# A change to a kernel

A Trainium2 kernel in raw Bass. Each change is traced through the code before it is run; then its result is given, and at the end why.

## The inputs

From the reference program:

~~~python
kernel_name = 'mk_early_fusion_d2_tok_img256_r4_790c99'
~~~

The reference program's inputs, by name, type and shape:

~~~text
x: float32 [64, 64, 64, 4]
txt: float32 [64, 32, 64]
L0_tok_W: float32 [128, 4]
L0_tok_b: float32 [128]
L0_attn_Win: float32 [64, 64]
L0_attn_bin_: float32 [64]
L0_attn_Wout: float32 [64, 64]
L0_attn_bout: float32 [64]
L0_attn_A: float32 [4, 64, 64]
L0_attn_Bm: float32 [4, 64, 64]
L0_attn_Cm: float32 [4, 64, 64]
L0_attn_Dm: float32 [4, 64, 64]
L0_ffn_gate_w: float32 [64, 16]
L0_ffn_gate_b: float32 [16]
L0_ffn_w1: float32 [16, 64, 128]
L0_ffn_b1: float32 [16, 128]
L0_ffn_w2: float32 [16, 128, 64]
L0_ffn_b2: float32 [16, 64]
L0_ffn_gamma: float32 [64]
L0_ffn_beta: float32 [64]
L1_attn_Wq: float32 [64, 512]
L1_attn_bq: float32 [512]
L1_attn_Wk: float32 [64, 512]
L1_attn_bk: float32 [512]
L1_attn_Wv: float32 [64, 512]
L1_attn_bv: float32 [512]
L1_attn_Wu: float32 [512, 64]
L1_attn_bu: float32 [64]
L1_ffn_U_i: float32 [64, 64]
L1_ffn_V_i: float32 [64, 64]
L1_ffn_b_i: float32 [64]
L1_ffn_U_f: float32 [64, 64]
L1_ffn_V_f: float32 [64, 64]
L1_ffn_b_f: float32 [64]
L1_ffn_U_c: float32 [64, 64]
L1_ffn_V_c: float32 [64, 64]
L1_ffn_b_c: float32 [64]
L1_ffn_U_o: float32 [64, 64]
L1_ffn_V_o: float32 [64, 64]
L1_ffn_b_o: float32 [64]
~~~

## The kernel

This version passes the check below. Parts that the changes do not touch are left out, as marked.

~~~python
from contextlib import ExitStack
import concourse.bass as bass
from concourse import mybir
F32 = mybir.dt.float32
F32R = mybir.dt.float32r
BF16 = mybir.dt.bfloat16
ALU = mybir.AluOpType
ACT = mybir.ActivationFunctionType
AX_X = mybir.AxisListType.X
def early_fusion(nc, x, txt, tok_W, tok_b, Win, bin_, Wout, bout, A, Bm, Cm, Dm,
                 gate_w, gate_b, w1, b1, w2, b2, gamma, beta,
                 Wq, bq, Wk, bk, Wv, bv, Wu, bu,
                 U_i, V_i, b_i, U_c, V_c, b_c, U_o, V_o, b_o, out):
    NB, TX, D, NF = x.shape
    TT = txt.shape[1]
    T = TX + TT
    NM = T // 2
    NK = NM // 2
    TOK = T * NB
    L = A.shape[0]
    HD = tok_W.shape[0]
    E, _, F = w1.shape
    NH = Wq.shape[1] // D
    NP = NH // 2
    EPS = 1e-5
    NEG = -1e30
    CH = 8
    NC = NM // CH
    KC = 4
    NJ = NK // KC
    QM = 4
    NQ = NM // QM
    RB = 32
# ... lines 34 to 38 left out
    with ExitStack() as ctx:
        def sb(name, shape, dt=F32):
            return ctx.enter_context(nc.sbuf_tensor(name, shape, dt))
# ... lines 42 to 44 left out
        X = sb("X", [128, NM, D])
        UT = sb("UT", [128, NK, 2, D])
        UF = sb("UF", [128, NK, 128])
# ... lines 48 to 51 left out
        XD = sb("XD", [128, TOK])
        EX = sb("EX", [128, 4096])
        LS = sb("LS", [128, 448])
        ident = sb("ident", [128, 128])
        identb = sb("identb", [128, 128], BF16)
# ... lines 57 to 70 left out
        BB = sb("BB", [D, L, 2, D])
        WB = sb("WB", [128, L, WBW + 1])
        scr = sb("scr", [128, 1])
        lnab = sb("lnab", [128, L, 2])
        Cx = sb("Cx", [128, T])
        st = sb("st", [128, 4, NM])
# ... lines 77 to 89 stand in the diff
        mask = sb("mask", [128, RB], BF16)
        maskT = sb("maskT", [128, NP, RB])
        valid = sb("valid", [128, 1])
        W3T = sb("W3T", [128, 3, NP, D])
# ... lines 94 to 102 left out
        sems = {}
        def S(name):
            if name not in sems:
                sems[name] = sem(name)
# ... lines 107 to 116 stand in the diff
        XF = XD[0:D + 1, :]
        CW = 1024
        Xcen, Xsqr, Xnrm = [t[:, 0:512].rearrange("p (m d) -> p m d", d=D) for t in (XC, Y2, Y1)]
        AO = XD
# ... lines 121 to 123 left out
        UTf = UT[:, :, :, :].rearrange("p k h d -> p (k h d)")
# ... lines 125 to 129 left out
        XT = UTf[:, 2048:2560].rearrange("p (n x d) -> p n x d", n=2, x=4)
        HN = NB // 2
# ... lines 132 to 136 left out
        HB = LS[:, 10 * HN:14 * HN].rearrange("p (a c) -> p a c", a=4)
# ... lines 138 to 210 left out
        def bank4(b):
            return PS[:, b, :].rearrange("p (k c) -> p k c", k=KC)
        def grant(eng, name, n):
            for _ in range(n):
                eng.nop().then_inc(S(name), 1)
        def XDp():
            return XD.rearrange("p (m a c) -> p m a c", a=2, c=128)
        def xs_pe(pe, lnp, after):
            for c in range(NC):
                pe.wait_ge(S("ln_o"), lnp * NC + c + 1)
                if c >= 2:
                    pe.wait_ge(S("xs_l"), 2 * (c - 1))
                for k in range(4):
                    last = pe.transpose(PS[:, 4 + c % 2, k * 128:k * 128 + 128],
                                        X[:, c * CH + 2 * k:c * CH + 2 * k + 2, :].rearrange("p m d -> p (m d)"), ident[:, :])
                last.then_inc(S("xs_tp"), 1)
                if c:
                    after(c - 1)
            after(NC - 1)
        def xs_act(act, after):
# ... lines 231 to 250 stand in the diff
                for v in range(1 << r):
                    n = GA >> r
                    UNITS.append((r, r * (NB // GA) + g, GA * g + n * v, n, RB * (r + 1), v == 0, v == (1 << r) - 1))
        JOBS = [0]
# ... lines 255 to 278 left out
        def _(sp):
# ... lines 280 to 282 left out
            for c in XFOLD:
                for s in range(2):
                    sp.dma_start(Xr[64 * s:64 * s + 64, c * CH:(c + 1) * CH, :],
                                 xv[s, :, c * CH:(c + 1) * CH, :]).then_inc(S("ld_x%d" % c), 16)
            tv = txt.rearrange("b (m s) d -> s b m d", s=2)
            for s in range(2):
                sp.dma_start(H[64 * s:64 * s + 64, TX // 2:NM, :], tv[s]).then_inc(S("ld_txt"), 16)
            sp.wait_ge(S("bds0"), 1)
            for s in range(2):
                r = slice(64 * s, 64 * s + 64)
                sp.dma_start(bds[r, 0, r], Win).then_inc(S("ld_bd"), 16)
                sp.dma_start(bds[r, 1:L + 1, r], Dm.rearrange("l o i -> o l i")).then_inc(S("ld_bd"), 16)
                sp.dma_start(bds[r, L + 1, r], Wout).then_inc(S("ld_bd"), 16)
            sp.dma_start(binr[:, :], bin_.rearrange("(a n) -> a n", a=1).to_broadcast([128, D])).then_inc(S("ld_bd"), 16)
            sp.dma_start(boutr[:, :], bout.rearrange("(a n) -> a n", a=1).to_broadcast([128, D])).then_inc(S("ld_bd"), 16)
            for s in range(2):
# ... lines 299 to 308 stand in the diff
            sp.dma_start(bus[0:D, 0:1], bu.rearrange("(p a) -> p a", a=1)).then_inc(S("ld_at"), 16)
            sp.dma_start(Wus[:, :, :], Wu.rearrange("(c p) o -> p c o", p=128)).then_inc(S("ld_at"), 16)
            for g, (u, v, b) in enumerate(((U_i, V_i, b_i), (U_c, V_c, b_c), (U_o, V_o, b_o))):
                sp.dma_start(U3[0:D, g, :], u).then_inc(S("ld_ls"), 16)
                sp.dma_start(U3[D:D + 1, g, :], b.rearrange("(a n) -> a n", a=1)).then_inc(S("ld_ls"), 16)
                for h in range(2):
# ... lines 315 to 320 stand in the diff
                for h in range(2):
                    sp.dma_start(ov[h, :, bass.ds(2 * i, 2), :], X[64 * h:64 * h + 64, bass.ds(2 * i, 2), :]).then_inc(S("st"), 16)
            sp.wait_ge(S("st"), 16 * 2 * (T // 4))
        @block.gpsimd
        def _(pool):
            done = {}
            def seq(ins, name):
                done[name] = done.get(name, 0) + 1
                ins.then_inc(S(name), 1)
                pool.wait_ge(S(name), done[name])
            seq(pool.memset(bds[:, :, :], 0.0), "bds0")
            seq(pool.memset(ident[:, :], 0.0), "id0")
            seq(pool.affine_select(out=ident[:, :], in_=ident[:, :], compare_op=ALU.not_equal, fill=1.0,
                               base=0, pattern=[[-1, 128]], channel_multiplier=1), "ident")
            seq(pool.memset(o128[:, :], 1.0 / HD), "cst")
            seq(pool.memset(cD[:, :], 1.0 / D), "cst")
            seq(pool.memset(mhalf[:, :], -0.5), "cst")
            seq(pool.memset(WB[:, :, :], 0.0), "cst")
            seq(pool.memset(lnab[:, :, 0], 1.0 / D), "cst")
            seq(pool.memset(lnab[:, :, 1], EPS), "cst")
# ... lines 341 to 351 stand in the diff
                r = slice(RB * h, RB * h + RB)
                seq(pool.affine_select(out=mask[r, :], in_=mask[r, :], compare_op=ALU.is_gt, fill=NEG, base=0,
                                   pattern=[[-1, RB]], channel_multiplier=1), "mask")
                seq(pool.affine_select(out=valid[r, :], in_=valid[r, :], compare_op=ALU.is_gt, fill=0.0, base=0,
                                   pattern=[[0, 1]], channel_multiplier=1), "mask")
            seq(pool.memset(maskT[:, :, :], 0.0), "mask")
            for h in range(128 // RB):
                r = slice(RB * h, RB * h + RB)
                seq(pool.affine_select(out=maskT[r, :, :], in_=maskT[r, :, :], compare_op=ALU.is_gt, fill=NEG, base=0,
                                   pattern=[[0, NP], [1, RB]], channel_multiplier=-1), "mask")
            seq(pool.memset(bus[D:128, :], 0.0), "bus0")
            for e in range(E):
                seq(pool.memset(rev[:, e:e + 1], float(E - e)), "rev")
            ln_pool(pool, 0, lambda c: halves(X)[:, c % (NC // 2) * CH:(c % (NC // 2) + 1) * CH, c // (NC // 2), :], order=FOLD)
            pool.wait_ge(S("ld_at"), 16 * 8)
# ... lines 367 to 378 stand in the diff
            with pool.Fori(0, L) as l:
                for j in range(NJ):
                    ssm_scale(pool, l, j)
            ln_pool(pool, 1, lambda c: X[:, c * CH:(c + 1) * CH, :])
            pool.wait_ge(S("ln_c"), 2 * NC)
            pool.tensor_tensor(H[:, :, :], H[:, :, :], bet[:, :].unsqueeze(1).to_broadcast([128, NM, D]), ALU.add).then_inc(S("hb"), 1)
            def power(j, r):
                pool.wait_ge(S("ln_v"), ln_no(j, r))
                pool.tensor_tensor(st[:, 3, ln_part(r)], st[:, 2, ln_part(r)], mhalf[:, 0:CH], ALU.pow).then_inc(S("ln_r"), 1)
            def settle(j, r):
                dst = (Ygam, Ynrm)[r]
                power(j, r)
                pool.wait_ge(S("ln_r"), ln_no(j, r))
                pool.tensor_tensor(dst, Ycen[:, r, :, :], st[:, 3, ln_part(r)].unsqueeze(2).to_broadcast([128, CH, D]),
                                   ALU.mult).then_inc(S("ln_o"), 1)
                if r == 0:
                    pool.wait_ge(S("ln_o"), ln_no(j, r))
                    pool.tensor_tensor(dst, dst, gam[:, :].unsqueeze(1).to_broadcast([128, CH, D]), ALU.mult).then_inc(S("f_g"), 1)
# ... lines 397 to 422 left out
        def _(act):
# ... lines 424 to 433 left out
            for i, c in enumerate(XFOLD):
                act.wait_ge(S("ld_x%d" % c), 32)
                act.activation(H[:, c * CH:(c + 1) * CH, :].rearrange("p m d -> p (m d)"), xcol(c, 0), ACT.Identity,
                               bias=wm[:, NF:NF + 1], scale=wm[:, 0:1]).then_inc(S("tok0"), 1)
# ... lines 438 to 445 left out
            with act.Fori(0, L) as l:
                act.activation(scr[:, :], mhalf[:, 0:1], ACT.Gelu)
                for w in range(NJ + 3):
# ... lines 449 to 457 left out
                    if 0 <= w - 3 < NJ:
                        j = w - 3
                        act.wait_ge(S("s_tp"), l * NJ + NJ + j + 1)
                        act.activation(UF[:, j * KC:(j + 1) * KC, :], bank4(4 + j % 2), ACT.Copy).then_inc(S("s_uf"), 1)
            ln_act(act, 1)
            def gates_exp(p):
                m = slice(*GPART[p])
                act.wait_ge(S("gchain"), gates_done(p, GEXP))
                act.activation(gs[:, 4, m], gs[:, 3, m], ACT.Exp).then_inc(S("g_exp"), 1)
            xs_act(act, lambda c: gates_exp(0) if c == 4 else None)
            act.wait_ge(S("p_mm"), 1)
            for h in range(2):
                act.activation(MMs[:, :, h, :], PS[:, 6 + h, 0:2 * D].rearrange("p (c d) -> p c d", d=D), ACT.Copy,
                               scale=D ** -0.5).then_inc(S("MMs"), 1)
# ... lines 472 to 479 stand in the diff
                act.wait_ge(S("ln_c"), ln_no(j, r))
                act.activation(Ysqr[:, r, :, :], Ycen[:, r, :, :], ACT.Square).then_inc(S("ln_q"), 1)
            def turned(j, a):
                if a == 0:
                    act.wait_ge(S("xs_tp"), NC + j + 1)
# ... lines 485 to 516 stand in the diff
                    act.wait_ge(S("a_s"), first_unit(G - 1))
                act.activation(Ub[G % 2][:, :, 2 * half, :], PS[:, 6, :].rearrange("p (b i) -> p b i", i=RB), ACT.Copy).then_inc(S("u_ev0"), 1)
            def z_out(u):
                r, G, b0, n, w = UNITS[u][0:5]
                o = b0 % GA
                for k in range(n // 4):
# ... lines 523 to 528 left out
                    act.activation(Zs[G % 2][:, o + k:o + n:n // 4, :], PS[:, 4, :].rearrange("p (x c) -> p x c", x=4),
                                   ACT.Copy).then_inc(S("z_ev0"), 1)
# ... lines 531 to 595 left out
        def _(dve):
# ... lines 597 to 633 left out
            dve.wait_ge(S("ld_bd"), 16 * 8)
            for j in range(NJ):
                dve.wait_ge(S("w_mm"), j + 1)
# ... lines 637 to 644 stand in the diff
                def back(j):
                    n = l * NJ + j + 1
                    sj = slice(j * KC * 2, (j + 1) * KC * 2)
                    dve.wait_ge(S("s_q"), n)
                    dve.tensor_reduce(st[:, 2, sj], Y2[:, j * 512:j * 512 + 512].rearrange("p (a d) -> p a d", d=D),
                                      AX_X, ALU.add).then_inc(S("s_v0"), 1)
                    dve.wait_ge(S("s_v0"), n)
                    dve.tensor_scalar(st[:, 2, sj], st[:, 2, sj], lnab[:, bass.ds(l, 1), 0], lnab[:, bass.ds(l, 1), 1],
                                      ALU.mult, ALU.add).then_inc(S("s_v"), 1)
# ... lines 654 to 670 left out
            for j in range(NJ):
                dve.wait_ge(S("o_mm"), j + 1)
                hv = view_km(H)[:, j * KC:(j + 1) * KC, :, :]
                dve.tensor_tensor(hv, PS[:, j % 3, :].rearrange("p (k h d) -> p k h d", h=2, d=D), hv, ALU.add).then_inc(S("o_h"), 1)
            ln_dve(dve, 1, H, lambda c: dve.wait_ge(S("o_h"), 2 * (c % (NC // 2)) + 2))
            def gate(p, k):
                a, b = GPART[p]
                n = b - a
                def tile(i):
                    return Y1[:, NM * E * i:NM * E * (i + 1)].rearrange("p (m e) -> p m e", e=E)[:, a:b, :]
                def stat(i):
                    return gs[:, i, a:b]
                def spread(i):
                    return stat(i).unsqueeze(2).to_broadcast([128, n, E])
# ... lines 685 to 691 stand in the diff
                    dve.wait_ge(S("g_exp"), p + 1)
                if p or k:
                    dve.wait_ge(S("gchain"), gates_done(p, k))
                if k == 0:
                    op = dve.tensor_tensor(LG.rearrange("p (q r) e -> p q r e", r=2), lps,
                                           gbr[:, :].unsqueeze(1).unsqueeze(1).to_broadcast([128, n // 2, 2, E]), ALU.add)
                elif k in (1, 7):
                    op = dve.tensor_reduce(stat(k // 7), LG, AX_X, ALU.max)
# ... lines 700 to 707 left out
                elif k == 6:
                    op = dve.scalar_tensor_tensor(LG, K1, -3e38, LG, ALU.mult, ALU.add)
                elif k == 12:
                    op = dve.tensor_tensor(stat(3), stat(1), stat(0), ALU.subtract)
                elif k == 13:
                    op = dve.tensor_scalar(stat(5), stat(4), 1.0, None, ALU.add)
                elif k == 14:
# ... lines 715 to 731 stand in the diff
                dve.wait_ge(S("wsc"), 1)
                for k in range(2):
                    t = slice(0, 2 * NP) if k == 0 else slice(2 * NP, 3 * NP)
                    dve.tensor_reduce(s3[:, t], PS[:, 6 + k, 0:(2 - k) * NP * D].rearrange("p (c d) -> p c d", d=D), AX_X, ALU.add).then_inc(S("s3"), 1)
                dve.wait_ge(S("s3"), 2)
                dve.scalar_tensor_tensor(s3[:, :], s3[:, :], -1.0 / D, b3[:, :, :].rearrange("p a c -> p (a c)"), ALU.mult, ALU.add).then_inc(S("s3"), 1)
                dve.wait_ge(S("s3"), 3)
                for k in range(2):
                    t = slice(0, 2) if k == 0 else slice(2, 3)
                    n = (2 - k) * NP
                    dve.tensor_tensor(W3T[:, t, :, :].rearrange("p a c d -> p (a c) d"), PS[:, 6 + k, 0:n * D].rearrange("p (c d) -> p c d", d=D),
                                      s3[:, 2 * NP * k:2 * NP * k + n].unsqueeze(2).to_broadcast([128, n, D]), ALU.add).then_inc(S("W3T"), 1)
            def first_gates(c):
# ... lines 745 to 756 stand in the diff
            def settle(j, k):
                def step(*ks):
                    return k in ks
                if step(0, 1, 2, 3):
                    q, odd = k // 2, k % 2
                    ps = PS[:, 7, :].rearrange("p (m a d) -> p m a d", a=2, d=D)[:, :, odd, :]
                    y = Ysum[:, q * QM:(q + 1) * QM, :]
                    if odd:
                        dve.wait_ge(S("mo_y"), 4 * j + k)
                        dve.tensor_tensor(y, ps, y, ALU.add).then_inc(S("mo_y"), 1)
                    else:
                        dve.wait_ge(S("mo_tp"), 2 * j + q + 1)
                        dve.tensor_tensor(y, ps, X[:, bass.ds(j * CH + q * QM, QM), :], ALU.add).then_inc(S("mo_y"), 1)
                if step(8):
                    dve.wait_ge(S("f_g"), j + 1)
                    h = H[:, bass.ds(j * CH, CH), :]
                    dve.tensor_tensor(h, h, Ygam, ALU.add).then_inc(S("f_h"), 1)
                    dve.wait_ge(S("f_h"), j + 1)
                r = 0 if k < 8 else 1
                src = H[:, bass.ds(j * CH, CH), :] if r else Ysum
                if step(4, 9):
                    if not r:
                        dve.wait_ge(S("mo_y"), 4 * j + 4)
                    dve.tensor_reduce(st[:, 0, ln_part(r)], src, AX_X, ALU.add).then_inc(S("ln_s"), 1)
                if step(5, 10):
                    dve.wait_ge(S("ln_s"), ln_no(j, r))
                    dve.scalar_tensor_tensor(Ycen[:, r, :, :], st[:, 0, ln_part(r)].unsqueeze(2).to_broadcast([128, CH, D]), -1.0 / D,
                                             src, ALU.mult, ALU.add).then_inc(S("ln_c"), 1)
                if step(6, 11):
                    dve.wait_ge(S("ln_q"), ln_no(j, r))
                    dve.tensor_reduce(st[:, 2, ln_part(r)], Ysqr[:, r, :, :], AX_X, ALU.add).then_inc(S("ln_v0"), 1)
                if step(7, 12):
                    dve.wait_ge(S("ln_v0"), ln_no(j, r))
                    dve.tensor_scalar(st[:, 2, ln_part(r)], st[:, 2, ln_part(r)], 1.0 / D, EPS, ALU.mult, ALU.add).then_inc(S("ln_v"), 1)
                if step(13, 14):
                    a = k - 13
                    r = slice(64 * a, 64 * a + 64)
                    dve.wait_ge(S("xs_h"), 2 * (NC + j) + a + 1)
# ... lines 795 to 818 stand in the diff
                dve.wait_ge(S("a_u"), 4 * G + 2 * half + 2)
                if G >= 2:
                    dve.wait_ge(S("a_s"), first_unit(G - 1))
# ... lines 822 to 947 left out
        def _(pe):
# ... lines 949 to 986 left out
            def normalised(j):
# ... lines 988 to 990 left out
                for k in range(KC):
                    mm = pe.transpose(PS[:, 4 + j % 2, k * 128:k * 128 + 128], xk[:, j * KC + k, :, :].rearrange("p h d -> p (h d)"), ident[:, :])
                mm.then_inc(S("w_tp"), 1)
            def win(j):
# ... lines 995 to 997 left out
                for k in range(KC):
                    mm = pe.matmul(PS[:, j % 3, k * 128:k * 128 + 128], UF[:, j * KC + k, :], bdt[:, 0, :], start=True, stop=True)
                mm.then_inc(S("w_mm"), 1)
            def toeplitz(l, j):
                pe.wait_ge(S("s_uf"), l * NJ + j + 1)
                for tt in range(2 * KC * j, 2 * KC * (j + 1)):
                    o = T // 2 - 1 - tt
                    r = slice(64 * (tt % 2), 64 * (tt % 2) + 64)
                    mm = pe.matmul(PS[r, 6, 0:T], UF[:, tt // 2, r],
# ... lines 1007 to 1009 left out
            def du(l, j):
                if j >= 3:
                    pe.wait_ge(S("s_gelu"), l * NJ + j - 2)
                for k in range(KC):
                    mm = pe.matmul(PS[:, j % 3, k * 128:k * 128 + 128], UF[:, j * KC + k, :],
                                   bdt[:, l + 1, :], start=(k == 0), stop=False)
            def spread(j):
                c = Cx[:, :].rearrange("p (h k s) -> p s k h", h=2, s=2)
                for s in range(2):
                    r = slice(64 * s, 64 * s + 64)
                    mm = pe.matmul(PS[r, j % 3, :].rearrange("p (k h d) -> p k h d", h=2, d=D), ii[:, :].bitcast(F32),
                                   c[:, s, j * KC:(j + 1) * KC, :].unsqueeze(3).to_broadcast([128, KC, 2, D]), start=False, stop=True)
                mm.then_inc(S("s_du"), 1)
            def feature_major(j):
                for k in range(KC):
                    mm = pe.transpose(PS[:, 4 + j % 2, k * 128:k * 128 + 128], UT[:, j * KC + k, :, :].rearrange("p h d -> p (h d)"), ident[:, :])
# ... lines 1026 to 1035 left out
            for j in range(NJ):
# ... lines 1037 to 1041 left out
                feature_major(j)
                if j == 0:
                    pe.wait_ge(S("p_wb"), 2)
                else:
# ... lines 1046 to 1053 stand in the diff
            toeplitz(0, NJ - 1)
            for j in range(1, 3):
                du(0, j)
            def layer(l, last=False):
# ... lines 1058 to 1076 left out
            for j in range(NJ):
# ... lines 1078 to 1082 left out
                for k in range(KC):
                    last = pe.matmul(PS[:, j % 3, k * 128:k * 128 + 128], UF[:, j * KC + k, :], bdt[:, L + 1, :], start=True, stop=True)
                last.then_inc(S("o_mm"), 1)
            pe.wait_ge(S("ld_at"), 16 * 8)
            for k in range(3):
                for c in range(NP):
                    last = pe.transpose(PS[:, 6 + k // 2, (k % 2 * NP + c) * D:(k % 2 * NP + c + 1) * D],
                                        W3s[:, k, c * 128:(c + 1) * 128], ident[0:D, 0:D])
# ... lines 1091 to 1097 stand in the diff
                    r = slice(64 * (m % 2), 64 * (m % 2) + 64)
                    p = int(m >= GPART[1][0])
                    o = (m - GPART[p][0]) // 2 * E
                    last = pe.matmul(PS[:, 2 * p + m % 2, o:o + E], XD[r, m * 128:(m + 1) * 128],
                                     GWs[r, :], start=True, stop=True)
                last.then_inc(S("gt_mm"), 1)
            xs_pe(pe, 1, logits)
            pe.wait_ge(S("W3T"), 2)
            for c in range(NP):
                for h in range(2):
                    r = slice(64 * h, 64 * h + 64)
                    pe.matmul(PS[64 * (c % 2):64 * (c % 2) + 64, 6 + h, c // 2 * D:(c // 2 + 1) * D], W3T[r, 0, c, :], W3T[r, 1, c, :],
                              start=True, stop=True)
            for c in range(NP):
                for h in range(2):
                    r = slice(64 * h, 64 * h + 64)
                    last = pe.matmul(PS[r, 6 + h, (2 + c) * D:(3 + c) * D], W3T[r, 2, c, :], Wus[r, c, :], start=True, stop=True)
# ... lines 1115 to 1142 stand in the diff
                    pe.wait_ge(S("xs_l"), 2 * (NC + j))
                for k in range(QM):
                    last = pe.transpose(PS[:, 7, k * 128:(k + 1) * 128], MO[:, q * 512 + k * 128:q * 512 + (k + 1) * 128], ident[:, :])
                last.then_inc(S("mo_tp"), 1)
            def norm_out(j):
                pe.wait_ge(S("ln_o"), ln_no(j, 1))
                pe.wait_ge(S("mo_y"), 4 * j + 4)
                for k in range(4):
# ... lines 1151 to 1197 stand in the diff
                r, b0 = G // (NB // GA), G % (NB // GA) * GA
                pe.wait_ge(S("u_ev0"), nU)
                pe.wait_ge(S("u_ev1"), nU)
                pe.wait_ge(S("o_ev"), nO)
                pe.wait_ge(S("xt_ev"), nX)
                pe.wait_ge(S("xs_h"), 2 * NC + 4 * r + 4)
                pe.wait_ge(S("xs_l"), 2 * NC + 4 * r + 4)
# ... lines 1205 to 1208 left out
            def score(u):
# ... lines 1210 to 1214 left out
                if r == 0:
                    for x in range(4):
                        for k in range(4):
                            for a in range(2):
                                p = slice(64 * a, 64 * a + 64)
                                mm = pe.matmul(PS[RB * k:RB * k + RB, a, x * 128:(x + 1) * 128], XAb[p, b0 + 4 * x + k, 0:RB],
# ... lines 1221 to 1228 left out
                for a in range(2):
                    mm = pe.matmul(scores(UNITS[u])[:, a, :, RB * r:RB * r + RB], identb[:, :],
                                   mask[:, :].unsqueeze(1).to_broadcast([128, n, RB]), start=False, stop=True)
                mm.then_inc(S("a_s"), 1)
            def turn_s(u):
                pe.wait_ge(S("st_ev"), u + 1)
                for a in range(2):
                    for x in range(4):
                        mm = pe.transpose(PS[:, a, x * 128:(x + 1) * 128], Pb[u % 3][:, a, x * 128:(x + 1) * 128], ident[:, :])
                mm.then_inc(S("a_s"), 1)
            def turn_p(u):
                W = rows(UNITS[u])
# ... lines 1241 to 1243 left out
                for a in range(2):
                    for x in range(4):
                        mm = pe.transpose(PS[0:W, 2 + a, x * 128:(x + 1) * 128], Pb[u % 3][:, a, x * W:(x + 1) * W], ident[:, :])
                mm.then_inc(S("a_t"), 1)
            def turn_keys(u, nU):
# ... lines 1249 to 1252 left out
                for x in range(4):
                    for k in range(m):
                        mm = pe.matmul(PS[w * k:w * k + w, 7, x * D:(x + 1) * D], XAb[0:64, b0 + m * x + k, 0:w], ident[0:64, 0:64],
# ... lines 1256 to 1413 left out
~~~

## The check

Each version is built for the chip and then run in the instruction-level simulator with its race detector on. The run must end, and the outputs must be finite and agree with the reference within bounds. A version can fail by a data race, a semaphore race, a deadlock, NaN or inf, wrong values, a read of memory that it has not written, or a refusal by the build. The simulator fills memory that was never written with NaN and refuses most reads of bytes that still belong to an earlier tile.

## Change 1, to the kernel above

~~~diff
--- before.py
+++ after.py
@@ -77,13 +77,11 @@
         W1f = sb("W1f", [128, E, F])
         GWs = sb("GWs", [128, E])
         gbr = sb("gbr", [128, E])
-        b1s = sb("b1s", [E, F])
-        b1T = sb("b1T", [F, E])
+        gw0 = sb("gw0", [128, E])
+        zo = sb("zo", [128, 2])
         w2s = sb("w2s", [F, E, D])
-        b2f = sb("b2f", [3 * E, 2, D])
-        b2p = sb("b2p", [3 * E, 3, 2 * D], BF16)
         gs = sb("gs", [128, 8, NM])
-        sel = sb("sel", [64 + 3 * E, E, F], BF16)
+        gd = nc.dram_tensor("gd", [NC, E, CH * 128], F32)
         rev = sb("rev", [128, E])
         gam = sb("gam", [128, D])
         bet = sb("bet", [128, D])
@@ -107,10 +105,12 @@
             return sems[name]
         PS = ctx.enter_context(nc.psum_tensor("PS", [128, 8, 512], F32))
         W3s = XD[0:D, 0:3 * NH * D].rearrange("p (a c) -> p a c", a=3)
-        GPX = UT[:, :, :, :].rearrange("p k h d -> p (k h d)").bitcast(BF16)
-        GPT = GPX[:, 0:NM * 3 * E]
-        GP = UF[:, :, :].rearrange("p k c -> p (k c)").bitcast(BF16)
-        PSb = PS[:, :, :].bitcast(BF16)
+        G2 = UT[:, :, :, :].rearrange("p k h d -> p (k h d)")[:, 0:NC * 128].rearrange("p (c e m) -> p c e m", c=NC, e=E)
+        GT = EX[:, 0:NC * 128].rearrange("p (c t) -> p c t", c=NC)
+        b2d = EX[:, 2048:2560].rearrange("p (m d) -> p m d", m=CH)
+        W10 = EX[:, 0:E * F].rearrange("p (e f) -> p e f", e=E)
+        NS = 6
+        GB = UF[:, :, :].rearrange("p k c -> p (k c)").rearrange("p (n c) -> p n c", n=NS)
         MO = BIG[:, 0:2 * 512]
         Rb = Y2[:, 0:2048].rearrange("p (a c) -> p a c", a=4)
         Hb = XC[:, 0:2048].rearrange("p (a c) -> p a c", a=4)
@@ -231,20 +231,26 @@
             for c in range(NC):
                 act.wait_ge(S("xs_tp"), c + 1)
                 for a in range(2):
-                    act.activation(XDp()[0:64, 4 * c:4 * c + 4, a, :], bank4(4 + c % 2)[64 * a:64 * a + 64], ACT.Copy).then_inc(S("xs_h"), 1)
+                    if c + a == 0:
+                        act.wait_ge(S("zo"), 6)
+                    act.activation(XDp()[0:64, 4 * c:4 * c + 4, a, :], bank4(4 + c % 2)[64 * a:64 * a + 64], ACT.Identity,
+                                   bias=zo[0:64, 1:2], scale=zo[0:64, 0:1]).then_inc(S("xs_h"), 1)
                 after(c)
         def xs_dve(dve, after):
             for c in range(NC):
                 for a in range(2):
                     dve.wait_ge(S("xs_h"), 2 * c + a + 1)
-                    dve.tensor_copy(XDp()[64:128, 4 * c:4 * c + 4, a, :], bank4(4 + c % 2)[64 * a:64 * a + 64]).then_inc(S("xs_l"), 1)
+                    if c + a == 0:
+                        dve.wait_ge(S("zo"), 6)
+                    dve.tensor_scalar(XDp()[64:128, 4 * c:4 * c + 4, a, :], bank4(4 + c % 2)[64 * a:64 * a + 64], zo[64:128, 0:1], zo[64:128, 1:2],
+                                      ALU.mult, ALU.add).then_inc(S("xs_l"), 1)
                 after(c)
         GPART = ((0, 2 * CH), (2 * CH, NM))
-        GOPS, GEXP = 24, 13
+        GOPS, GEXP = 19, 13
         def gates_done(p, k):
             return GOPS * p + k
         def gate_bank(c):
-            return 2 + c if c < 2 else 7
+            return 4 + c % 2
         UNITS = []
         for r in range(NR):
             for g in range(NB // GA):
@@ -299,10 +305,12 @@
                 sp.dma_start(W1f[64 * s:64 * s + 64, :, :],
                              w1.rearrange("e h f -> h e f")).then_inc(S("ld_w1"), 16)
                 sp.dma_start(GWs[64 * s:64 * s + 64, :], gate_w).then_inc(S("ld_w1"), 16)
-            sp.dma_start(b1s[:, :], b1).then_inc(S("ld_moe"), 16)
+            sp.dma_start(W10, w1[:, 0, :].rearrange("(a e) f -> a e f", a=1).to_broadcast([128, E, F])).then_inc(S("ld_w1"), 16)
+            sp.dma_start(gw0[:, :], gate_w[0:1, :].to_broadcast([128, E])).then_inc(S("ld_w1"), 16)
             sp.dma_start(w2s[:, :, :], w2.rearrange("e f h -> f e h")).then_inc(S("ld_moe"), 16)
-            for g in range(3):
-                sp.dma_start(b2f[E * g:E * g + E, 0, :], b2).then_inc(S("ld_moe"), 16)
+            sp.wait_ge(S("b2z"), 1)
+            for m in range(CH):
+                sp.dma_start(b2d[m:128:CH, m, :], b2).then_inc(S("ld_moe"), 16)
             for k in range(3):
                 sp.dma_start(b3[:, k, :], (bq, bk, bv)[k].rearrange("(c p) -> p c", p=128), allow_slow_non_contiguous=True).then_inc(S("ld_at"), 16)
                 sp.dma_start(W3s[:, k, :], (Wq, Wk, Wv)[k]).then_inc(S("ld_at"), 16)
@@ -315,6 +323,30 @@
                     sp.dma_start(V3[64 * h:64 * h + 64, g, :], v).then_inc(S("ld_ls"), 16)
             for t, v, n in ((gbr, gate_b, E), (gam, gamma, D), (bet, beta, D)):
                 sp.dma_start(t[:, :], v.rearrange("(a n) -> a n", a=1).to_broadcast([128, n])).then_inc(S("ld_moe"), 16)
+            sp.wait_ge(S("w1c"), 2)
+            for h in range(2):
+                sp.dma_start(W1f[64 * h:64 * h + 1, :, :], b1.rearrange("(a e) f -> a e f", a=1)).then_inc(S("ld_b1"), 16)
+            def gates_write(c):
+                sp.wait_ge(S("g_t"), c + 1)
+                sp.dma_start(gd[c, :, :].rearrange("e t -> (e t)").rearrange("(p t) -> p t", p=128), GT[:, c, :]).then_inc(S("gdw"), 16)
+            def gates_spread(n):
+                if n >= NS:
+                    sp.wait_ge(S("m_x"), n - NS + 1)
+                q, p = n // (E // 2), n % (E // 2)
+                for h in range(2):
+                    sp.dma_start(GB[64 * h:64 * h + 64, n % NS, :],
+                                 gd[q // 2, 2 * p + h:2 * p + h + 1, q % 2 * 512:q % 2 * 512 + 512].to_broadcast([64, 512])).then_inc(S("gb%d" % (n % NS)), 16)
+            for n in range(NQ * E // 2):
+                if n == 0:
+                    gates_write(0)
+                    gates_write(1)
+                    sp.wait_ge(S("gdw"), 32)
+                if n == 22:
+                    for c in range(2, NC):
+                        gates_write(c)
+                if n == 2 * E:
+                    sp.wait_ge(S("gdw"), 16 * NC)
+                gates_spread(n)
             ov = out.rearrange("b (m s) d -> s b m d", s=2)
             with sp.Fori(0, T // 4) as i:
                 sp.wait_ge(S("l_out"), 2 * i + 2)
@@ -341,11 +373,11 @@
             seq(pool.memset(lnab[:, L - 1, 0:1], (1.0 + EPS) / D), "cst")
             seq(pool.memset(lnab[:, L - 1, 1:2], EPS * EPS), "cst")
             seq(pool.tensor_copy(identb[:, :], ident[:, :]), "identb")
-            seq(pool.memset(sel[:, :, :], 0.0), "sel")
-            for g in range(3):
-                for r in range(2):
-                    seq(pool.affine_select(out=sel[:, :, :], in_=sel[:, :, :], compare_op=ALU.not_equal, fill=1.0,
-                                       base=-E * g - 64 * r, pattern=[[-1, E], [0, F]], channel_multiplier=1), "sel")
+            seq(pool.memset(b2d, 0.0), "b2z")
+            for k in range(2):
+                seq(pool.memset(zo[:, k:k + 1], 1.0 - k), "zo")
+                for h in range(2):
+                    seq(pool.memset(zo[64 * h:64 * h + 1, k:k + 1], 1.0 * k), "zo")
             seq(pool.memset(mask[:, :], 0.0), "mask")
             seq(pool.memset(valid[:, :], 1.0), "mask")
             for h in range(NP):
@@ -367,12 +399,9 @@
             pool.wait_ge(S("ld_ls"), 16 * 12)
             for t, f in ((b3[:, :, :], 1.0 / D), (U3[:, 0:3:2, :], 0.5), (V3[:, 0:3:2, :], 0.25), (V3[:, 1, :], 0.5)):
                 seq(pool.tensor_scalar(t, t, f, None, ALU.mult), "wsc")
-            pool.wait_ge(S("ld_moe"), 16 * 8)
-            seq(pool.memset(b2p[:, :, D:2 * D], 0.0), "b2z")
-            for i in range(3):
-                seq(pool.tensor_copy(b2p[:, i, 0:D], b2f[:, i % 2, :]), "b2c")
-                if i < 2:
-                    seq(pool.tensor_tensor(b2f[:, (i + 1) % 2, :], b2f[:, i % 2, :], b2p[:, i, 0:D], ALU.subtract), "b2c")
+            pool.wait_ge(S("ld_w1"), 16 * 6)
+            seq(pool.tensor_tensor(W1f[:, :, :], W1f[:, :, :], W10, ALU.subtract), "w1c")
+            seq(pool.tensor_tensor(GWs[:, :], GWs[:, :], gw0[:, :], ALU.subtract), "w1c")
             pool.wait_ge(S("ln_c"), NC)
             pool.wait_ge(S("ld_bd"), 16 * 8)
             pool.tensor_tensor(H[:, :, :], H[:, :, :], boutr[:, :].unsqueeze(1).to_broadcast([128, NM, D]), ALU.add).then_inc(S("hb"), 1)
@@ -472,8 +501,8 @@
                 r = slice(64 * h, 64 * h + 64)
                 act.activation(NPt[r, :, :], PS[r, 6 + h, 2 * D:(2 + NP) * D].rearrange("p (c d) -> p c d", d=D), ACT.Copy).then_inc(S("NPt"), 1)
             def gates_out(c):
-                act.wait_ge(S("gp_tp"), c + 1)
-                act.activation(GP[0:64 + 3 * E, c * CW:(c + 1) * CW], PSb[0:64 + 3 * E, gate_bank(c), :], ACT.Copy).then_inc(S("gp"), 1)
+                act.wait_ge(S("g_tp"), c + 1)
+                act.activation(GT[:, c, :], PS[:, gate_bank(c), 0:128], ACT.Copy).then_inc(S("g_t"), 1)
             for c in range(2):
                 gates_out(c)
             def square(j, r):
@@ -485,32 +514,32 @@
                 r = slice(64 * a, 64 * a + 64)
                 act.activation(XAc[0:64, j, :, a, :, :], PS[r, 7, :].rearrange("p (k s b) -> p k s b", k=4, s=2),
                                ACT.Identity, bias=1.0).then_inc(S("xs_h"), 1)
+            def product_out(q):
+                act.wait_ge(S("m_d"), E // 2 * (q + 1))
+                act.activation(MO[:, q % 2 * 512:q % 2 * 512 + 512], PS[:, 6, :], ACT.Copy).then_inc(S("m_mo"), 1)
             def experts(i, first=False):
-                for qq in range(2):
-                    for e in range(E):
-                        n = i * 2 * E + qq * E + e
-                        P = qq * (E // 2) + e // 2
-                        act.wait_ge(S("m_z"), n + 1)
-                        act.wait_ge(S("m_h"), n + 1)
-                        act.activation(Rb[:, e % 4, :], PS[:, e % 4, :], ACT.Relu, bias=b1T[:, e:e + 1]).then_inc(S("m_r"), 1)
-                        if e == 1 and not (first and qq == 0):
-                            act.wait_ge(S("m_d"), i * 2 * E + qq * E + 4)
-                            act.activation(MO[:, (1 - qq) * 512:(2 - qq) * 512], PS[:, 6, :], ACT.Copy).then_inc(S("m_mo"), 1)
-                        if first and (qq, e) == (0, 12):
-                            gates_exp(1)
-                        if first and P >= 12 and e % 2:
-                            gates_out(P - 10)
-                        if not first and e % 2:
-                            if P in (7, 12):
-                                square(i - 1, (P - 7) // 5)
-                            if P == 14:
-                                turned(i - 1, 0)
-                                turned(i - 1, 1)
+                for P in range(E):
+                    n = i * E + P
+                    act.wait_ge(S("m_z"), n + 1)
+                    if n >= 2:
+                        act.wait_ge(S("m_d"), n - 1)
+                    act.activation(Hb[:, n % 2 * 2:n % 2 * 2 + 2, :], PS[:, n % 2 * 2:n % 2 * 2 + 2, :], ACT.Relu).then_inc(S("m_h"), 1)
+                    if P % (E // 2) == 0 and n:
+                        product_out(n // (E // 2) - 1)
+                    if first and P == 6:
+                        gates_exp(1)
+                    if first and P >= 11 and P < 15:
+                        gates_out(P - 9)
+                    if not first:
+                        if P in (7, 12):
+                            square(i - 1, (P - 7) // 5)
+                        if P == 14:
+                            turned(i - 1, 0)
+                            turned(i - 1, 1)
             experts(0, first=True)
             for i in range(1, NC):
                 experts(i)
-            act.wait_ge(S("m_d"), NQ * E + 4)
-            act.activation(MO[:, 512:1024], PS[:, 6, :], ACT.Copy).then_inc(S("m_mo"), 1)
+            product_out(NQ - 1)
             def u_out(G, half):
                 act.wait_ge(S("a_u"), 4 * G + 2 * half + 1)
                 if G >= 2:
@@ -637,8 +666,6 @@
                 dve.tensor_tensor(ssm_cols(UT, j).rearrange("p (a d) -> p a d", d=D),
                                   PS[:, j % 3, :].rearrange("p (a d) -> p a d", d=D),
                                   binr[:, :].unsqueeze(1).to_broadcast([128, KC * 2, D]), ALU.add).then_inc(S("w_u"), 1)
-            dve.wait_ge(S("p_b1"), 1)
-            dve.tensor_copy(b1T[:, :], PS[:, 7, 0:E]).then_inc(S("b1T"), 1)
             with dve.Fori(0, L) as l:
                 dve.wait_ge(S("s_cps"), l + 1)
                 dve.tensor_copy(Cx[:, :], PS[:, 6, 0:T]).then_inc(S("s_cc"), 1)
@@ -685,7 +712,6 @@
                 LG, SC, K1, K2 = tile(0), tile(1), tile(2), tile(3)
                 revb = rev[:, :].unsqueeze(1).to_broadcast([128, n, E])
                 lps = PS[:, 2 * p:2 * p + 2, 0:n // 2 * E].rearrange("p r (q e) -> p q r e", e=E)
-                gp = GPT.rearrange("p (m g e) -> p m g e", g=3, e=E)[:, a:b, :, :]
                 if k == 0:
                     dve.wait_ge(S("gt_mm"), b // CH)
                 elif k == GEXP:
@@ -715,17 +741,13 @@
                     op = dve.reciprocal(stat(6), stat(5))
                 elif k == 15:
                     op = dve.tensor_tensor(stat(7), stat(4), stat(6), ALU.mult)
-                elif k in (16, 17):
+                elif k < 18:
                     K = K1 if k == 16 else K2
                     op = dve.tensor_tensor(K, K, spread(k - 10), ALU.mult)
-                elif k == 18:
-                    op = dve.tensor_tensor(LG, K1, K2, ALU.add)
-                elif k in (19, 21, 23):
-                    op = dve.tensor_copy(gp[:, :, (k - 19) // 2, :], (LG, SC, K1)[(k - 19) // 2])
-                elif k == 20:
-                    op = dve.tensor_tensor(SC, LG, gp[:, :, 0, :], ALU.subtract)
                 else:
-                    op = dve.tensor_tensor(K1, SC, gp[:, :, 1, :], ALU.subtract)
+                    ca, cb = a // CH, b // CH
+                    op = dve.tensor_tensor(G2[:, ca:cb, :, :].rearrange("p c e m -> p c m e"), K1.rearrange("p (c m) e -> p c m e", m=CH),
+                                           K2.rearrange("p (c m) e -> p c m e", m=CH), ALU.add)
                 op.then_inc(S("gchain"), 1)
             def weights():
                 dve.wait_ge(S("p_w3"), 1)
@@ -745,12 +767,10 @@
                 if c == 0:
                     weights()
                 if c == 1:
-                    dve.wait_ge(S("ld_moe"), 16 * 8)
+                    dve.wait_ge(S("ld_moe"), 16 * 12)
                     dve.wait_ge(S("rev"), E)
-                    for m in (GPART[1][0], NM):
-                        dve.memset(GPX[:, m * 3 * E:(m + 1) * 3 * E], 0.0).then_inc(S("gpz"), 1)
                 if c >= 2:
-                    for k in range((0, 6, 13, 19)[c - 2], (6, 13, 19, GOPS)[c - 2]):
+                    for k in range((0, 6, 13, 17)[c - 2], (6, 13, 17, GOPS)[c - 2]):
                         gate(0, k)
             xs_dve(dve, first_gates)
             gate(1, 0)
@@ -795,24 +815,37 @@
                     dve.tensor_scalar(XAc[64:128, j, :, a, :, :], PS[r, 7, :].rearrange("p (k s b) -> p k s b", k=4, s=2),
                                       1.0, None, ALU.add).then_inc(S("xs_l"), 1)
             SETTLE = {2: (0, 1), 4: (2, 3), 5: (4,), 6: (5,), 7: (6, 7), 9: (8,), 10: (9,), 11: (10,), 12: (11, 12), 15: (13, 14)}
+            def weigh(n):
+                q, p = n // (E // 2), n % (E // 2)
+                dve.wait_ge(S("gb%d" % (n % NS)), 32 * (n // NS + 1))
+                if n >= 4:
+                    dve.wait_ge(S("m_z"), n - 3)
+                dve.tensor_tensor(Rb[:, n % 4, :], XD[:, q * 512:(q + 1) * 512], GB[:, n % NS, :], ALU.mult).then_inc(S("m_x"), 1)
+            def bias_in(c):
+                dve.wait_ge(S("b2x"), c + 1)
+                xc = X[:, c * CH:(c + 1) * CH, :]
+                dve.tensor_tensor(xc, PS[:, gate_bank(c), :].rearrange("p (m d) -> p m d", d=D), xc, ALU.add).then_inc(S("b2a"), 1)
             def experts(i, first=False):
-                for qq in range(2):
-                    for e in range(E):
-                        n = i * 2 * E + qq * E + e
-                        dve.wait_ge(S("m_r"), n + 5)
-                        dve.wait_ge(S("m_g"), n + 1)
-                        dve.wait_ge(S("m_d"), n + 1)
-                        dve.tensor_tensor(Hb[:, e % 4, :], PS[:, 4 + e % 2, :], Rb[:, e % 4, :], ALU.mult).then_inc(S("m_h"), 1)
-                        step = qq * E + e
-                        if first and step < 12:
-                            gate(1, step + 1)
-                        if first and 14 <= step <= GOPS:
-                            gate(1, step - 1)
-                        if not first and e % 2:
-                            for k in SETTLE.get(step // 2, ()):
-                                settle(i - 1, k)
+                for P in range(E):
+                    n = i * E + P
+                    if n + 2 < NQ * E // 2:
+                        weigh(n + 2)
+                    if first:
+                        if P == 0:
+                            bias_in(0)
+                            bias_in(1)
+                        for k in ((1, 2), (3, 4), (5, 6), (7, 8), (9, 10), (11, 12), (), (13, 14, 15), (16, 17), (18,))[P] if P < 10 else ():
+                            gate(1, k)
+                        if P >= 12:
+                            bias_in(P - 10)
+                    else:
+                        for k in SETTLE.get(P, ()):
+                            settle(i - 1, k)
+            weigh(0)
+            weigh(1)
             experts(0, first=True)
             dve.wait_ge(S("hb"), 2)
+            dve.wait_ge(S("b2a"), NC)
             for i in range(1, NC):
                 experts(i)
             def u_out(G, half):
@@ -1046,8 +1079,6 @@
                     toeplitz(0, j - 1)
                 if j + 3 < NJ:
                     win(j + 3)
-            pe.wait_ge(S("ld_moe"), 16 * 8)
-            pe.transpose(PS[:, 7, 0:E], b1s[:, :], ident[0:E, 0:E]).then_inc(S("p_b1"), 1)
             pe.wait_ge(S("w_u"), NJ)
             pe.wait_ge(S("ii"), 2)
             du(0, 0)
@@ -1091,7 +1122,7 @@
             last.then_inc(S("p_w3"), 1)
             def logits(c):
                 if c == 0:
-                    pe.wait_ge(S("ld_w1"), 16 * 4)
+                    pe.wait_ge(S("ld_w1"), 16 * 6)
                     pe.wait_ge(S("o_h"), NJ)
                 pe.wait_ge(S("xs_l"), 2 * c + 2)
                 for m in range(c * CH, (c + 1) * CH):
@@ -1115,28 +1146,23 @@
             last.then_inc(S("p_mm"), 1)
             def gates_turn(c):
                 if c >= 2:
-                    pe.wait_ge(S("gp"), c)
-                for k in range(8):
-                    o = (c * 8 + k) * 3 * E
-                    for r in range(2):
-                        last = pe.transpose(PSb[64 * r:64 * r + 64, gate_bank(c), k * 128:(k + 1) * 128], GPX[:, o:o + 64], identb[:, :])
-                last.then_inc(S("gp_tp"), 1)
-            pe.wait_ge(S("gchain"), gates_done(1, 1))
-            pe.wait_ge(S("gpz"), 2)
-            pe.wait_ge(S("identb"), 1)
+                    pe.wait_ge(S("b2a"), c - 1)
+                pe.transpose(PS[:, gate_bank(c), 0:128], G2[:, c, :, :].rearrange("p e m -> p (e m)"), ident[:, :]).then_inc(S("g_tp"), 1)
+            def bias_out(c):
+                pe.wait_ge(S("g_t"), c + 1)
+                pe.matmul(PS[:, gate_bank(c), :], GT[:, c, :], b2d.rearrange("p m d -> p (m d)"), start=True, stop=True).then_inc(S("b2x"), 1)
+            pe.wait_ge(S("gchain"), gates_done(0, GOPS))
+            pe.wait_ge(S("xs_l"), 2 * NC)
             for c in range(2):
                 gates_turn(c)
+            pe.wait_ge(S("ld_moe"), 16 * 12)
+            for c in range(2):
+                bias_out(c)
             pe.wait_ge(S("NPt"), 2)
-            pe.wait_ge(S("b2c"), 5)
-            pe.wait_ge(S("b2z"), 1)
-            pe.wait_ge(S("sel"), 7)
-            pe.wait_ge(S("ld_moe"), 16 * 8)
-            grant(pe, "m_r", 4)
-            grant(pe, "m_h", 4)
-            grant(pe, "m_d", 4)
-            grant(pe, "m_mo", 2)
+            pe.wait_ge(S("ld_b1"), 32)
+            pe.wait_ge(S("gchain"), gates_done(1, 1))
             def sums_out(j, q):
-                pe.wait_ge(S("m_mo"), 2 * j + q + 3)
+                pe.wait_ge(S("m_mo"), 2 * j + q + 1)
                 if q:
                     pe.wait_ge(S("mo_y"), 4 * j + 2)
                 else:
@@ -1151,47 +1177,40 @@
                     last = pe.transpose(PS[:, 7, k * 128:k * 128 + 128], Ynrm[:, 2 * k:2 * k + 2, :].rearrange("p m d -> p (m d)"), ident[:, :])
                 last.then_inc(S("xs_tp"), 1)
             def down(n):
-                q, p = n // E, n % E
-                if p == 0:
-                    pe.wait_ge(S("m_mo"), q + 2)
-                    for g in range(3):
-                        pe.matmul(PS[:, 6, :], b2p[:, g, :], GP[0:3 * E, q * 512:(q + 1) * 512], start=(g == 0), stop=False)
-                for e in (p, p + 1):
-                    pe.matmul(PS[64 * (e % 2):64 * (e % 2) + 64, 6, :], w2s[:, e, :], Hb[:, e % 4, :],
-                              start=False, stop=(p == E - 2)).then_inc(S("m_d"), 1)
+                q, p = n // (E // 2), n % (E // 2)
+                pe.wait_ge(S("m_h"), n + 1)
+                if p == 0 and q:
+                    pe.wait_ge(S("m_mo"), q)
+                for h in range(2):
+                    mm = pe.matmul(PS[64 * h:64 * h + 64, 6, :], w2s[:, 2 * p + h, :], Hb[:, n % 2 * 2 + h, :], start=(p == 0), stop=(p == E // 2 - 1))
+                mm.then_inc(S("m_d"), 1)
             def up(n):
-                q, p = n // E, n % E
-                pe.wait_ge(S("m_r"), n + 2)
-                for e in (p, p + 1):
-                    r = slice(64 * (e % 2), 64 * (e % 2) + 64)
-                    pe.matmul(PS[:, e % 4, :], W1f[r, e, :], XD[r, q * 512:(q + 1) * 512], start=True, stop=True).then_inc(S("m_z"), 1)
-            def weigh(n):
-                q, p = n // E, n % E
-                pe.wait_ge(S("m_h"), n + 4)
-                for e in (p, p + 1):
-                    r = slice(64 * (e % 2), 64 * (e % 2) + 3 * E)
-                    pe.matmul(PS[:, 4 + e % 2, :], sel[r, e, :], GP[r, q * 512:(q + 1) * 512], start=True, stop=True).then_inc(S("m_g"), 1)
-            for n in range(0, NQ * E, 2):
-                i, P = n // (2 * E), n // 2 % E
-                if n == 0:
-                    pe.wait_ge(S("gp"), 2)
-                if P == 0 and i:
-                    pe.wait_ge(S("gp"), i + 1)
+                p = n % (E // 2)
+                pe.wait_ge(S("m_x"), n + 1)
+                if n >= 2:
+                    pe.wait_ge(S("m_h"), n - 1)
+                for h in range(2):
+                    r = slice(64 * h, 64 * h + 64)
+                    mm = pe.matmul(PS[:, n % 2 * 2 + h, :], W1f[r, 2 * p + h, :], Rb[r, n % 4, :], start=True, stop=True)
+                mm.then_inc(S("m_z"), 1)
+            for n in range(NQ * E // 2):
+                i, P = n // E, n % E
                 up(n)
-                weigh(n)
                 if n:
-                    down(n - 2)
-                if i == 0 and P >= 12:
-                    if P == 12:
+                    down(n - 1)
+                if i == 0 and P >= 10:
+                    if P == 10:
                         pe.wait_ge(S("gchain"), gates_done(1, GOPS))
-                    gates_turn(P - 10)
+                    if P > 11:
+                        bias_out(P - 10)
+                    if P > 10 and P < 15:
+                        gates_turn(P - 9)
                 if i and P in (2, 4):
                     sums_out(i - 1, P // 4)
                 if i and P == 14:
                     norm_out(i - 1)
-            pe.wait_ge(S("m_h"), NQ * E + 4)
-            down(NQ * E - 2)
-            pe.wait_ge(S("m_mo"), NQ + 2)
+            down(NQ * E // 2 - 1)
+            pe.wait_ge(S("m_mo"), NQ)
             pe.wait_ge(S("xs_h"), 4 * NC - 2)
             pe.wait_ge(S("xs_l"), 4 * NC - 2)
             def queries(G, half, nU, nO, nX):
~~~

### Trace

1. Hunks in order.
- Buffers: `b1s`, `b1T`, `b2f`, `b2p`, `sel` go; `gw0`, `zo` and DRAM `gd` come.
- Views: `G2` in UT; `GT`, `b2d`, `W10` in EX; `GB` in UF.
- `xs_act`/`xs_dve`: scale and bias come from `zo`; semaphore `zo`.
- `GOPS` 24 to 19; `gate_bank` becomes banks 4 and 5.
- SP: `ld_w1` now has 6 DMAs, `ld_moe` loses `b1` and three `b2f`, and gains eight `b2d`; new `ld_b1`, `gdw`, `gb0..5`.
- Pool: `sel` is replaced by `b2z` and `zo`; the `ld_moe` wait and the `b2p` block are replaced by a `ld_w1` wait and `w1c`.
- ACT: `g_t`, `product_out`, Relu into `Hb` with `m_h`.
- DVE: `b1T` copy gone, gate op 18 writes `G2`, `gpz` gone, `weigh` (`m_x`), `bias_in` (`b2a`).
- PE: `p_b1` and its `ld_moe` wait gone, `ld_w1` 96, `g_tp`, `b2x`, new `up`/`down`, grants removed.

2. Sizes. The `P` ranges and `first_gates` give NC=6, hence NM=48; NB=64, D=64, E=16, NQ=12. UT and UF hold 3072 floats each. `G2` takes 768 of UT, below `XT` at 2048. `GB` is 6 x 512 = 3072, exact. `GT` is 0:768 of EX, and `b2d` starts at 2048, where `W10` (16 x F, F=128 by the use of W1f output partitions) ends. Other uses of EX and of Xr are left out.

3. Do the algebra and layout hold? `zo` column 0 is 1 with rows 0 and 64 at 0; column 1 is 0 with those rows at 1. XD row 0 becomes 1. Because normalised features sum to zero, subtracting row 0 of w1 from all rows leaves the product unchanged, frees row 0, and b1 takes it. `GWs` row 0 is 0, and `gbr` adds the gate bias. Gate weights are nonnegative, so scaling the input before Relu equals scaling after. Semaphore `zo` counts 2 x (1+2) = 6, matching the wait.

4. Gate layout. Transposing `G2[:, c]` puts (e,m) at partition 8e+m; `gd[c,e,m*128+t]` matches XD's column m*128+t. `b2d[m:128:8, m, :]` has 16 partitions for the 16 rows of b2, so `bias_out` gives the sum over e of g*b2. Correct.

5. Does GT overwrite W10 while Pool reads it? Pool passes `w1c` before its `ssm_scale` loop, and the layers, `o_h` and the logits follow it. PE reaches `gates_turn(0)` after that. The same chain orders the reads of `GWs`. Closed. `ld_b1` waits for `w1c` 2 and PE waits for `ld_b1` 32 before the first `up`.

6. MoE ring. `up(0)` fills banks 0,1 and `up(1)` banks 2,3, after gchain 20 (gate(1,0) has read banks 2,3). `up(n)` waits m_h n-1; Hb reuse waits m_d n-1; Rb reuse waits m_z n-3. Middle trip n=48: m_x 49, m_h 47. Last n=95: Hb slot 1, m_d 94. `down(8)` waits m_mo 1, given by `product_out(0)` at ACT n=8 after m_d 8, which PE's `down(7)` supplies after `up(8)`. No cycle. MO slot 0 is rewritten at n=16i+8, after `sums_out(i-1,0)` at P=2: m_d orders it.

7. Does DVE read its own XD writes unsafely in `weigh(0)`? gb0 follows gdw, g_t, g_tp, and PE's `pe.wait_ge(S("xs_l"), 2 * NC)`. Closed by that wait; the same wait protects banks 4 and 5 for `gates_turn`.

8. Could SP stall the ring at n==22? It waits for g_t 6, having issued spreads 0..21. `gates_spread(21)` needs m_x 16, `weigh(15)` at DVE P=13. That follows `bias_in(2)` at P=12, which needs b2x 3 from PE n=12, g_t 3 from ACT P=11, and g_tp 3 from PE n=11. PE's gchain 38 at n=10 is met by DVE P=9. `gates_turn(5)` at n=14 needs b2a 4, given at DVE P=13. No deadlock. For n<32 the spreads touch chunks 0,1 only; n=32 waits gdw 96. Each gb slot reaches 32 before its `weigh`, and a refill waits for m_x, so increments do not mix.

9. Waits that went with removed blocks. `ld_moe` carries w2s (1), b2d (8), gbr, gam, bet (3) = 12 DMAs, and the DVE and PE waits of 16*12 match. Formerly Pool had `pool.wait_ge(S("ld_moe"), 16 * 8)` before the SSM loop; it is deleted with `b2p`. Does Pool still read any of these tiles? Yes: after `pool.wait_ge(S("ln_c"), 2 * NC)` it runs `pool.tensor_tensor(H[...], H[...], bet[...]..., ALU.add)`.

10. Is `bet` ordered by another route? The new Pool waits are `b2z`, `zo`, `ld_w1` 96 and `w1c`, which say nothing about ld_moe. `ln_c` 12 comes from DVE's `ln_dve(dve, 1, ...)`. DVE's own ld_moe wait sits in `first_gates(1)`, inside `xs_dve`, after that LN. PE's early ld_moe wait before `p_b1`, which could have ordered the SSM chain, is deleted too; its remaining wait stands after `gates_turn`. ACT shows no ld_moe wait before LN 1. SP never waits on ld_moe.

11. Does queue position help? The `ld_ls` DMAs precede the bet DMA, and the Trainium skill's DMA page says completion is not FIFO per issuing engine and that only the full completion count means the data has landed. Pool waits on nothing issued after bet. A wait in the left-out lines could order it, but every printed ld_moe count had to move from 8 to 12, and a left-out wait would appear in the diff had it been updated. The question stays open: nothing printed orders the read.

12. The later reader of `gam`, Pool's `settle`, follows `m_mo` and `mo_y`, hence PE's ld_moe wait; safe. `w2s` and `b2d` are behind the same wait, and `gbr` behind DVE's.

13. Weighing. The ring, layouts and new DMA round trip close. The fault is Pool's read of `bet` against SP's DMA write, unordered on any schedule. In time the DMA would land long before LN 1, so values would look right, but a detector of unordered accesses should report it. The forecast is a data race on `bet`.

Verdict before the run: it fails with a data race (chance of passing: 14 in 100).

### Result

The version failed with a data race.

~~~text
RaceCondition: Single-core race (core 0)
READ(bet) without proper synchronization with prior op WRITE(bet) that updates ld_moe to 192, but this READ only waited on ld_moe >= 144. The prior op is SDMA packets on HWDGE queue of SP (qSPDynamicHW) engines 0,1,2,3,4,5,6,7,8,9,10,11,12,13,14,15 (#57 on engine 0).
Prior Instruction I-111 :  SP DMACopy out=[dt.float32@bet_set:[[64, 128], [1, 64]]] in=[dt.float32@in_L0_ffn_beta_set:[[0, 128], [1, 64]]] queue=qSPDynamicHW mode=Copy oob_is_err=True cce_op=AluOpType.bypass single_packet=False ant_dge_precooked=True  update:S[ld_moe]+=16
Current Instruction I-680 :  PL TensorTensor wait:S[ln_c]>=12 out=[dt.float32@H_set:[[3072, 128], [1, 3072]]] in=[dt.float32@H_set:[[3072, 128], [1, 3072]], dt.float32@bet_set:[[64, 128], [0, 48], [1, 64]]] op=AluOpType.add  update:S[hb]++1
~~~

## Trying a fix

Steps 9 to 11 found it: I-680 is Pool's add of `bet`, I-111 its DMA, the twelfth on `ld_moe`, so 192 = 16 * 12. The 144 is nine DMAs, `w2s` and eight `b2d`, queued ahead of the `ld_ls` loads that Pool does await.

~~~diff
--- before.py
+++ after.py
@@ -411,4 +411,5 @@
             ln_pool(pool, 1, lambda c: X[:, c * CH:(c + 1) * CH, :])
             pool.wait_ge(S("ln_c"), 2 * NC)
+            pool.wait_ge(S("ld_moe"), 16 * 12)
             pool.tensor_tensor(H[:, :, :], H[:, :, :], bet[:, :].unsqueeze(1).to_broadcast([128, NM, D]), ALU.add).then_inc(S("hb"), 1)
             def power(j, r):
~~~

The wait asks for all twelve increments, so the `bet` write lands before the add, and Pool's later read of `gam` is covered too. No deadlock follows: SP issues these loads before its `w1c` wait, and its earlier `b2z` wait is met by Pool's setup. The remaining risk is a fault in the new expert ring or in buffers sharing EX and UT, hidden until now because the run stopped at `bet`. Chance of passing: 82 in 100.

The patched version passed the check.

The run confirms that a Pool wait for the full `ld_moe` count cures the fault: all twelve loads precede the add. It gives up no part of the change, and since all twelve loads share the semaphore, any smaller count could be reached before all of `bet`'s increments have arrived. No other printed reader needs mending. The risk that the forecast named in the expert ring and shared buffers did not show in the simulator; the patched version was not run on a chip.

## Why change 1 failed

The rule is in the message, and the Trainium skill's DMA page agrees: where several DMAs in flight share a semaphore, increments of the others can fill a smaller count, so by the count alone only the full one shows that a given load has landed. Before the change, `pool.wait_ge(S("ld_moe"), 16 * 8)` ahead of the SSM loop gave Pool that order; `pool.wait_ge(S("ld_w1"), 16 * 6)`, which took its place, counts other loads.

A chip has the same missing order. Whether stale bytes would ever be read there was not tested.

The trace in hindsight. The forecast of a data race on `bet` was right. Steps 9 and 10 decided it: the deleted Pool wait, the surviving read, and no other printed route. Step 11 kept a doubt about left-out lines, which the message settles: no wait there ordered this read behind the full count. Step 5 rests partly on `ssm_scale` and layer code that is left out, and step 2 on unseen uses of EX. The patched version leaves those parts as they were and passes, so the check found no fault in them.

To carry over. When a block is deleted together with the semaphore wait at its head, list every later access to any tile loaded under that semaphore, on that engine and on engines that it orders through semaphores, and find for each one a remaining route, direct or through other semaphores, that puts the load's completion before it.
